# Running sum of squares for the RMS norm: division of the accumulation between GpSimd and VectorE in the raw Bass AdaLN + ternary FFN kernel

A Trainium2 kernel in raw Bass, reviewed for correctness before it was run.

## The reference

~~~python
import numpy as np
import jax
import jax.numpy as jnp
def _softmax(x, axis=-1):
    return jax.nn.softmax(x, axis=axis)
def _gelu(x):
    return jax.nn.gelu(x, approximate=True)
def _silu(x):
    return jax.nn.silu(x)
def _sigmoid(x):
    return jax.nn.sigmoid(x)
def _layernorm(x, axis=-1, eps=1e-05):
    m = jnp.mean(x, axis=axis, keepdims=True)
    v = jnp.var(x, axis=axis, keepdims=True)
    return (x - m) / jnp.sqrt(v + eps)
def _scatter_add(tgt, idx, src, axis=0):
    return tgt.at[idx].add(src)
def _segment_sum(src, seg, n):
    return jax.ops.segment_sum(src, seg, n)
kernel_name = 'mk_adaln_ffn_d1_seqx_r4_b4e9ee'
def setup_inputs(seed: int=0):
    np.random.seed(seed)
    _w = jnp.asarray
    def _rec_inputs():
        import jax
        import jax.numpy as jnp
        _rk = jax.random.key(seed)
        x = -8.015e-05 + 0.9999 * jax.random.normal(jax.random.fold_in(_rk, 1), (32, 64, 512), jnp.float32)
        _lenS = 64 - jax.random.randint(jax.random.fold_in(_rk, 7), (32,), 0, max(1, 64 // 4) + 1, jnp.int32)
        _lenS2 = 64 - jax.random.randint(jax.random.fold_in(_rk, 8), (32,), 0, max(1, 64 // 4) + 1, jnp.int32)
        cond_1024 = 0.00191187 + 0.999416 * jax.random.normal(jax.random.fold_in(_rk, 11), (32, 256), jnp.float32)
        return (x, cond_1024)
    x, cond_1024 = _rec_inputs()
    def _L0_cond_setup():
        import jax, jax.numpy as jnp
        import numpy as np
        B, N, V_DIM, Q_DIM = (64, 100, 512, 256)
        key = jax.random.key(seed)
        k1, k2, k3, k4 = jax.random.split(key, 4)
        v = jax.random.normal(k1, (B, N, V_DIM), dtype=jnp.float32)
        q = jax.random.normal(k2, (B, Q_DIM), dtype=jnp.float32)
        W3 = jax.random.normal(k3, (Q_DIM, V_DIM), dtype=jnp.float32) * (1.0 / np.sqrt(Q_DIM))
        b3 = jnp.zeros((V_DIM,), dtype=jnp.float32)
        W2 = jax.random.normal(k4, (V_DIM, V_DIM), dtype=jnp.float32) * (1.0 / np.sqrt(V_DIM))
        b2 = jnp.zeros((V_DIM,), dtype=jnp.float32)
        return {'v': v, 'q': q, 'W3': W3, 'b3': b3, 'W2': W2, 'b2': b2}
    _L0_cond_all = _L0_cond_setup()
    _L0_cond_in = {k: v for k, v in _L0_cond_all.items() if k in ('W3', 'b3', 'W2', 'b2')}
    del _L0_cond_all
    def _L0_ffn_setup():
        import jax, jax.numpy as jnp
        import numpy as np
        DIM = 512
        HIDDEN = 2048
        GROUP = 64
        def _ternary_weight(w, group_size):
            wb = w.astype(jnp.bfloat16)
            wg = wb.reshape(-1, group_size)
            scale = jnp.clip(jnp.mean(jnp.abs(wg), axis=-1, keepdims=True), 1e-08, None)
            q = jnp.clip(jnp.round(wg / scale), -1.0, 1.0)
            qs = (q * scale).reshape(w.shape).astype(w.dtype)
            return w + jax.lax.stop_gradient(qs - w)
        def _rms_norm(x):
            eps = jnp.asarray(jnp.finfo(x.dtype).eps, x.dtype)
            ms = jnp.mean(jnp.square(x), axis=-1, keepdims=True)
            return x * jax.lax.rsqrt(ms + eps)
        key = jax.random.key(seed)
        k_x, k_fc, k_proj = jax.random.split(key, 3)
        x = jax.random.normal(k_x, (4, 1024, DIM), dtype=jnp.float32)
        W_fc = jax.random.normal(k_fc, (HIDDEN, DIM), dtype=jnp.float32) / np.sqrt(DIM)
        W_proj = jax.random.normal(k_proj, (DIM, HIDDEN), dtype=jnp.float32) / np.sqrt(HIDDEN)
        return {'x': x, 'W_fc': W_fc, 'W_proj': W_proj}
    _L0_ffn_all = _L0_ffn_setup()
    _L0_ffn_in = {k: v for k, v in _L0_ffn_all.items() if k in ('W_fc', 'W_proj')}
    del _L0_ffn_all
    return {'x': x, 'cond_1024': cond_1024, 'L0_cond_W3': _L0_cond_in['W3'], 'L0_cond_b3': _L0_cond_in['b3'], 'L0_cond_W2': _L0_cond_in['W2'], 'L0_cond_b2': _L0_cond_in['b2'], 'L0_ffn_W_fc': _L0_ffn_in['W_fc'], 'L0_ffn_W_proj': _L0_ffn_in['W_proj']}
def reference(x, cond_1024, L0_cond_W3, L0_cond_b3, L0_cond_W2, L0_cond_b2, L0_ffn_W_fc, L0_ffn_W_proj):
    import jax
    import jax.numpy as jnp
    def _L0_cond_ref(v, q, W3, b3, W2, b2):
        import jax, jax.numpy as jnp
        import numpy as np
        B, N, V_DIM, Q_DIM = (64, 100, 512, 256)
        q_emb = jax.nn.relu(q @ W3 + b3)
        n = v.shape[1]
        v_sum = jnp.sum(v, axis=1, keepdims=True)
        x = (n * v + v_sum) * q_emb[:, None, :]
        return jax.nn.relu(x @ W2 + b2)
    def _L0_ffn_ref(x, W_fc, W_proj):
        import jax, jax.numpy as jnp
        import numpy as np
        DIM = 512
        HIDDEN = 2048
        GROUP = 64
        def _ternary_weight(w, group_size):
            wb = w.astype(jnp.bfloat16)
            wg = wb.reshape(-1, group_size)
            scale = jnp.clip(jnp.mean(jnp.abs(wg), axis=-1, keepdims=True), 1e-08, None)
            q = jnp.clip(jnp.round(wg / scale), -1.0, 1.0)
            qs = (q * scale).reshape(w.shape).astype(w.dtype)
            return w + jax.lax.stop_gradient(qs - w)
        def _rms_norm(x):
            eps = jnp.asarray(jnp.finfo(x.dtype).eps, x.dtype)
            ms = jnp.mean(jnp.square(x), axis=-1, keepdims=True)
            return x * jax.lax.rsqrt(ms + eps)
        w1 = _ternary_weight(W_fc, GROUP)
        h = jnp.einsum('bsd,hd->bsh', x, w1)
        h = jnp.square(jax.nn.relu(h))
        hn = _rms_norm(h)
        w2 = _ternary_weight(W_proj, GROUP)
        return jnp.einsum('bsh,dh->bsd', hn, w2)
    x = x + _L0_ffn_ref(_L0_cond_ref(x, cond_1024, L0_cond_W3, L0_cond_b3, L0_cond_W2, L0_cond_b2), L0_ffn_W_fc, L0_ffn_W_proj)
    return x
_drawn_inputs = setup_inputs
def setup_inputs(seed=0):
    import zlib
    import numpy as np
    out = dict(_drawn_inputs(seed))
    spreads = {'L0_cond_b3': (0.0, 0.1), 'L0_cond_b2': (0.0, 0.1)}
    factors = {}
    for name, (base, spread) in spreads.items():
        noise = np.random.default_rng([zlib.crc32(name.encode()), seed]).standard_normal(out[name].shape)
        drawn = base * np.exp(spread * noise) if base else spread * noise
        out[name] = jnp.asarray(drawn.astype(out[name].dtype))
    for name, factor in factors.items():
        out[name] = (out[name] * factor).astype(out[name].dtype)
    return out
~~~

## The kernel before

This version passed the check below.

~~~python
from contextlib import ExitStack
import concourse.bass as bass
from concourse import mybir
ALU = mybir.AluOpType
ACT = mybir.ActivationFunctionType
AX = mybir.AxisListType
F32 = mybir.dt.float32
F32R = mybir.dt.float32r
BF16 = mybir.dt.bfloat16
P = 128
BANK = 512
TERN_GROUP = 64
MIN_SCALE = 1e-8
RMS_EPS = 2.0 ** -23
RAW_RING = 3
READ_RING = 3
RING = 2
ACC_RING = 3
SQ_RING = 2
AHEAD = 2
QUAD = 32
WARM_UP = 5
def wait(engine, semaphore, count):
    if count > 0:
        engine.wait_ge(semaphore, count)
def adaln_ffn(
    nc: bass.Bass,
    x: bass.AP,
    cond: bass.AP,
    w_q: bass.AP,
    b_q: bass.AP,
    w_v: bass.AP,
    b_v: bass.AP,
    w_fc: bass.AP,
    w_proj: bass.AP,
    out: bass.AP,
):
    BATCHES, N, D = x.shape
    Q = cond.shape[1]
    H = w_fc.shape[0]
    GROUPS = BATCHES * N // BANK
    TT = BANK // P
    KD = D // P
    KQ = Q // P
    HJ = H // P
    GB = BANK // N
    SG = 2 * BANK // TERN_GROUP
    UNITS = GROUPS * KD
    TILES = GROUPS * HJ
    assert D == BANK and GROUPS == 4 and TT == 4 and KD == 4
    def fc_pair(a):
        return w_fc[2 * a * P:2 * (a + 1) * P, :].rearrange("(i p) d -> p i d", p=P), 2 * a
    def proj_pair(c, a):
        return (w_proj[2 * a * P:2 * (a + 1) * P, c * BANK:(c + 1) * BANK].rearrange("(i p) h -> p i h", p=P),
                HJ + KD * c + 2 * a)
    PAIRS = []
    for c in range(HJ // TT):
        PAIRS += [fc_pair(2 * c), fc_pair(2 * c + 1), proj_pair(c, 0), proj_pair(c, 1)]
    def ready_pairs(at):
        return [first for _, first in PAIRS].index(at // 2 * 2) + 1
    SUMS_AT = 2
    STEP_AT_UNIT = {0: 0, 1: 1, 3: 2, 4: 3, 5: 4, 7: 5, 8: 6, 9: 7, 11: 8, 12: 9, 13: 10, 15: 11}
    STEP_AT_TILE = {1: 12, 3: 13, 5: 14, 7: 15}
    KEEP_AT_TILE = {8: 14, 9: 15}
    x_rows = x.rearrange("b n d -> (b n) d").rearrange("(g t p) d -> g p t d", p=P, t=TT)
    out_rows = out.rearrange("b n d -> (b n) d").rearrange("(g t p) d -> g t p d", p=P, t=TT)
    with ExitStack() as ctx:
        def sb(name, shape, dt):
            return ctx.enter_context(nc.sbuf_tensor(name, shape, dt))
        def psum(name, shape, dt):
            return ctx.enter_context(nc.psum_tensor(name, shape, dt))
        def sem(name):
            return ctx.enter_context(nc.semaphore(name))
        sum_mat = sb("sum_mat", [P, P], F32)
        ident_f = sb("ident_f", [P, P], F32)
        ones = sb("ones", [P, 1], F32)
        bq_t = sb("bq_t", [P, KD], F32)
        bv_t = sb("bv_t", [P, KD], F32)
        q_t = sb("q_t", [P, KD, BATCHES], F32)
        wv_sb = sb("wv_sb", [P, KD, D], F32)
        x_sb = sb("x_sb", [P, TT, D], F32)
        x1_t = sb("x1_t", [P, RING, KD, BANK], F32)
        h0_f = sb("h0_f", [P, RING, BANK], F32)
        h0_hi = sb("h0_hi", [P, KD, GROUPS * BANK], F32R)
        h0_lo = sb("h0_lo", [P, KD, GROUPS * BANK], F32R)
        w_t = sb("w_t", [P, 2 * HJ, BANK], F32R)
        raw = sb("raw", [P, RAW_RING, 2 * BANK], F32)
        w_abs = sb("w_abs", [P, READ_RING, 2 * BANK], BF16)
        w_sign = sb("w_sign", [P, READ_RING, 2 * BANK], BF16)
        w_scale = sb("w_scale", [P, RING, 2 * BANK], BF16)
        w_tern = sb("w_tern", [P, RING, 2 * BANK], BF16)
        w_turned = sb("w_turned", [P, 2 * TT, P], BF16)
        abs_sum = sb("abs_sum", [P, SG], F32)
        scale = sb("scale", [P, RING, SG], BF16)
        with nc.sbuf_tensor("x_odd", [P, TT, D], F32) as x_odd:
            pass
        y_split = sb("y_split", [P, 2 * RING, BANK], F32R)
        mean_sq = sb("mean_sq", [P, TT], F32)
        root = sb("root", [P, TT], F32)
        rstd = sb("rstd", [P, TT], F32)
        wq_sb = x1_t[:, 1, 0:KQ, :]
        cond_sb = h0_f[0:BATCHES, 0, 0:Q]
        cond_t = h0_f[:, 1, 0:KQ * BATCHES].rearrange("p (k b) -> p k b", k=KQ)
        y_hi = y_split[:, 0:RING, :]
        y_lo = y_split[:, RING:2 * RING, :]
        x_of = [x_sb[:], x_odd[:]]
        x_res = x_sb
        rstd0 = h0_f[:, 0, 0:TT]
        rsq = h0_f[:, 0, TT:2 * TT]
        half = h0_f[:, 0, 2 * TT:3 * TT]
        quad_mat = h0_f[:, 1, 0:P]
        part_sq = h0_f[:, 0, P:P + BANK // QUAD]
        o_sb = x1_t[:, 0]
        relu_y = x1_t[:, 1, 0:RING, :]
        y = x1_t[:, 1, RING:2 * RING, :]
        y_sq = wv_sb[:, 0:SQ_RING, :]
        sq_acc = wv_sb[:, SQ_RING, :]
        ps_out = psum("ps_out", [P, TT, BANK], F32)
        ps_acc = psum("ps_acc", [P, ACC_RING, BANK], F32)
        ps_x = psum("ps_x", [P, BANK], F32)
        ps_sq = ps_x[:, 0:BANK // QUAD]
        ident_ready = sem("ident_ready")
        consts_ready = sem("consts_ready")
        quad_made = sem("quad_made")
        cleared = sem("cleared")
        cond_loaded = sem("cond_loaded")
        wq_loaded = sem("wq_loaded")
        bias_loaded = sem("bias_loaded")
        wv_loaded = [sem(f"wv_loaded{i}") for i in range(KD)]
        x0_loaded = [sem(f"x0_loaded{t}") for t in range(TT)]
        x_loaded = [sem(f"x_loaded{i}") for i in range(2)]
        res_loaded = sem("res_loaded")
        raw_loaded = [sem(f"raw_loaded{i}") for i in range(RAW_RING)]
        condt_done = sem("condt_done")
        condt_ready = sem("condt_ready")
        q_done = sem("q_done")
        q_ready = sem("q_ready")
        xt_done = sem("xt_done")
        x1_ready = sem("x1_ready")
        h0_done = sem("h0_done")
        h0_relued = sem("h0_relued")
        h0_hi_done = sem("h0_hi_done")
        h0_split = sem("h0_split")
        abs_ready = sem("abs_ready")
        sign_ready = sem("sign_ready")
        sum_ready = sem("sum_ready")
        scale_ready = sem("scale_ready")
        spread_ready = sem("spread_ready")
        masked = sem("masked")
        picked = sem("picked")
        tern_ready = sem("tern_ready")
        turned = sem("turned")
        wt_ready = sem("wt_ready")
        hid_done = sem("hid_done")
        relued = sem("relued")
        y_ready = sem("y_ready")
        sq_ready = sem("sq_ready")
        sq_added = sem("sq_added")
        hi_done = sem("hi_done")
        split = sem("split")
        projected = sem("projected")
        tile_summed = sem("tile_summed")
        sq_summed = sem("sq_summed")
        part_summed = sem("part_summed")
        mean_ready = sem("mean_ready")
        root_ready = sem("root_ready")
        newton = sem("newton")
        rstd_ready = sem("rstd_ready")
        finished = sem("finished")
        stored = sem("stored")
        block = ctx.enter_context(nc.Block())
        def projected_at(v):
            g, j = v // HJ, v % HJ
            return (tile_summed, TT * (g + 1)) if j == HJ - 1 else (projected, (HJ - 1) * g + j + 1)
        def add_squares(engine, v):
            g, j = v // HJ, v % HJ
            engine.wait_ge(sq_ready, v + 1)
            if j == 1:
                wait(engine, part_summed, g)
                engine.tensor_tensor(sq_acc[:], y_sq[:, (v - 1) % SQ_RING, :], y_sq[:, v % SQ_RING, :], ALU.add
                                     ).then_inc(sq_added, 2)
            else:
                engine.wait_ge(sq_added, v)
                engine.tensor_tensor(sq_acc[:], sq_acc[:], y_sq[:, v % SQ_RING, :], ALU.add).then_inc(sq_added, 1)
        @block.sync
        def _(sp):
            def load_pair(i):
                wait(sp, sign_ready, i - RAW_RING + 1)
                sp.dma_start(raw[:, i % RAW_RING, :].rearrange("p (i w) -> p i w", i=2), PAIRS[i][0]
                             ).then_inc(raw_loaded[i % RAW_RING], 16)
            def turn_pair(i):
                sp.wait_ge(tern_ready, i + 1)
                wait(sp, wt_ready, i)
                sp.dma_start_transpose(out=w_turned[:], in_=w_tern[:, i % RING, :]).then_inc(turned, 16)
            def load_wv(i):
                cols = slice(i * P, (i + 1) * P)
                sp.dma_start(wv_sb[:, :, cols], w_v[:, cols].rearrange("(k p) d -> p k d", p=P)
                             ).then_inc(wv_loaded[i], 16)
            def load_x(g):
                wait(sp, xt_done, KD * (g - 1))
                sp.dma_start(x_of[g % 2], x_rows[g]).then_inc(x_loaded[g % 2], 16)
            def load_res(g):
                if g == 0:
                    sp.wait_ge(xt_done, KD * (GROUPS - 1))
                else:
                    sp.wait_ge(finished, TT * g)
                sp.dma_start(x_res[:], x_rows[g]).then_inc(res_loaded, 16)
            sp.dma_start(cond_sb, cond).then_inc(cond_loaded, 16)
            for t in range(TT):
                sp.dma_start(x_sb[:, t, :], x_rows[0, :, t, :]).then_inc(x0_loaded[t], 16)
            load_wv(0)
            load_pair(0)
            load_wv(1)
            load_pair(1)
            load_wv(2)
            load_wv(3)
            load_pair(2)
            load_x(1)
            load_pair(3)
            for i in range(len(PAIRS)):
                if i + RAW_RING + 1 < len(PAIRS):
                    load_pair(i + RAW_RING + 1)
                turn_pair(i)
                if i == 0:
                    load_x(2)
                if i == 3:
                    load_x(3)
                if i == 9:
                    load_res(0)
            for g in range(GROUPS):
                for t in range(TT):
                    sp.wait_ge(finished, TT * g + t + 1)
                    sp.dma_start(out_rows[g, t], o_sb[:, t, :]).then_inc(stored, 16)
                if g + 1 < GROUPS:
                    load_res(g + 1)
            sp.wait_ge(stored, 16 * TT * GROUPS)
        @block.tensor
        def _(pe):
            def sum_x_block(g, t, k):
                return pe.matmul(ps_out[:, k, t * P:(t + 1) * P], x_of[g % 2][:, t, k * P:(k + 1) * P], sum_mat[:],
                                 start=True, stop=True)
            def sum_x(g):
                pe.wait_ge(x_loaded[g % 2], 16 * ((g + 1) // 2))
                pe.wait_ge(x1_ready, KD * g)
                for k in range(KD):
                    for t in range(TT):
                        last = sum_x_block(g, t, k)
                    last.then_inc(xt_done, 1)
            def make_h0(u):
                g, m = u // KD, u % KD
                if g == 0:
                    pe.wait_ge(wv_loaded[m], 16)
                wait(pe, h0_relued, u - ACC_RING + 1)
                for k in range(KD):
                    if m == 0:
                        pe.wait_ge(x1_ready, KD * g + k + 1)
                    last = pe.matmul(ps_acc[:, u % ACC_RING, :], wv_sb[:, k, m * P:(m + 1) * P], x1_t[:, g % RING, k, :],
                                     start=(k == 0), stop=(k == KD - 1))
                last.then_inc(h0_done, 1)
            def hidden(v):
                g, j = v // HJ, v % HJ
                if v < ACC_RING:
                    pe.wait_ge(h0_relued, UNITS + v - ACC_RING + 1)
                else:
                    pe.wait_ge(relued, v - ACC_RING + 1)
                if g == 0 and j % 2 == 0:
                    pe.wait_ge(wt_ready, ready_pairs(j))
                if j == 0:
                    pe.wait_ge(h0_split, KD * (g + 1))
                for k in range(KD):
                    for part in (h0_hi, h0_lo):
                        last = pe.matmul(ps_acc[:, (UNITS + v) % ACC_RING, :], w_t[:, j, k * P:(k + 1) * P],
                                         part[:, k, g * BANK:(g + 1) * BANK],
                                         start=(k == 0 and part is h0_hi), stop=(k == KD - 1 and part is h0_lo))
                last.then_inc(hid_done, 1)
            def project_tile(v, t):
                g, j = v // HJ, v % HJ
                w = w_t[:, HJ + j, :]
                if j == 0:
                    wait(pe, finished, TT * (g - 1) + t + 1)
                for part in (y_hi, y_lo):
                    last = pe.matmul(ps_out[:, t, :], part[:, v % RING, t * P:(t + 1) * P], w,
                                     start=(j == 0 and part is y_hi), stop=(j == HJ - 1 and part is y_lo))
                if j == HJ - 1:
                    last.then_inc(tile_summed, 1)
                return last
            def project(v):
                g, j = v // HJ, v % HJ
                if g == 0 and j % TT == 0:
                    pe.wait_ge(wt_ready, ready_pairs(HJ + KD * (j // TT) + 2))
                pe.wait_ge(split, v + 1)
                for t in range(TT):
                    last = project_tile(v, t)
                if j < HJ - 1:
                    last.then_inc(projected, 1)
            def project_last_two():
                pe.wait_ge(split, TILES - 1)
                project_tile(TILES - 2, 0)
                project_tile(TILES - 2, 1)
                pe.wait_ge(split, TILES)
                project_tile(TILES - 1, 0)
                project_tile(TILES - 1, 1)
                for t in range(2, TT):
                    project_tile(TILES - 2, t)
                    project_tile(TILES - 1, t)
            def sum_squares(g):
                if g == GROUPS - 1:
                    pe.wait_ge(sq_added, HJ * (g + 1))
                    for t in range(TT):
                        last = pe.matmul(ps_sq[:, t:t + 1], sq_acc[:, t * P:(t + 1) * P], ones[:], start=True, stop=True)
                    last.then_inc(sq_summed, 1)
                    return
                pe.wait_ge(quad_made, 2 * P // QUAD)
                pe.wait_ge(part_summed, g + 1)
                pe.matmul(ps_sq, quad_mat, part_sq[:], start=True, stop=True).then_inc(sq_summed, 1)
            pe.wait_ge(ident_ready, 1)
            for i in range(WARM_UP):
                pe.matmul(ps_acc[:, 1, 0:P], ident_f[:], ident_f[:], start=True, stop=True)
            pe.wait_ge(cond_loaded, 16)
            for k in range(KQ):
                last = pe.transpose(ps_acc[:, 0, k * BATCHES:(k + 1) * BATCHES], cond_sb[:, k * P:(k + 1) * P],
                                    ident_f[0:BATCHES, 0:BATCHES])
            last.then_inc(condt_done, 1)
            pe.wait_ge(consts_ready, 1)
            for t in range(TT):
                if t == TT // 2:
                    pe.wait_ge(condt_ready, 1)
                    pe.wait_ge(wq_loaded, 16)
                    for m in range(KD):
                        for k in range(KQ):
                            last = pe.matmul(ps_x[:, m * BATCHES:(m + 1) * BATCHES], wq_sb[:, k, m * P:(m + 1) * P],
                                             cond_t[:, k, :], start=(k == 0), stop=(k == KQ - 1))
                    last.then_inc(q_done, 1)
                pe.wait_ge(x0_loaded[t], 16)
                for k in range(KD):
                    last = sum_x_block(0, t, k)
                    if t == TT - 1:
                        last.then_inc(xt_done, 1)
            for u in range(UNITS):
                if u % KD == SUMS_AT and u // KD + 1 < GROUPS:
                    sum_x(u // KD + 1)
                make_h0(u)
            for v in range(AHEAD):
                hidden(v)
            for v in range(TILES - 4):
                hidden(v + AHEAD)
                if v % HJ == HJ - 1:
                    sum_squares(v // HJ)
                project(v)
            hidden(TILES - 2)
            hidden(TILES - 1)
            project(TILES - 4)
            project(TILES - 3)
            sum_squares(GROUPS - 1)
            project_last_two()
        @block.vector
        def _(dve):
            def grouped(a):
                return a.rearrange("p (s w) -> p s w", w=TERN_GROUP)
            def sum_pair(i):
                dve.wait_ge(abs_ready, i + 1)
                wait(dve, scale_ready, i)
                dve.tensor_reduce(abs_sum[:], grouped(w_abs[:, i % READ_RING, :]), AX.X, ALU.add).then_inc(sum_ready, 1)
                dve.wait_ge(sum_ready, i + 1)
                wait(dve, spread_ready, i - RING + 1)
                dve.tensor_scalar(scale[:, i % RING, :], abs_sum[:], 0.5 / TERN_GROUP, MIN_SCALE,
                                  ALU.mult, ALU.max).then_inc(scale_ready, 1)
            def ternary_pair(i):
                mask = w_abs[:, i % READ_RING, :]
                dve.wait_ge(spread_ready, i + 1)
                dve.tensor_tensor(mask, mask, w_scale[:, i % RING, :], ALU.is_gt).then_inc(masked, 1)
                dve.wait_ge(masked, i + 1)
                dve.wait_ge(sign_ready, i + 1)
                dve.tensor_tensor(mask, mask, w_sign[:, i % READ_RING, :], ALU.mult).then_inc(picked, 1)
                dve.wait_ge(picked, i + 1)
                wait(dve, turned, 16 * (i - RING + 1))
                dve.tensor_tensor(w_tern[:, i % RING, :], mask, w_scale[:, i % RING, :], ALU.mult).then_inc(tern_ready, 1)
            def step(i):
                if i + 1 < len(PAIRS):
                    sum_pair(i + 1)
                ternary_pair(i)
            def scale_x(g, k):
                dve.wait_ge(xt_done, KD * g + k + 1)
                wait(dve, h0_done, KD * (g - 1))
                x1 = x1_t[:, g % RING, k, :].rearrange("p (b n) -> p b n", n=N)
                dve.tensor_tensor(x1, ps_out[:, k, :].rearrange("p (b n) -> p b n", n=N),
                                  q_t[:, k, g * GB:(g + 1) * GB].rearrange("p (b o) -> p b o", o=1).to_broadcast([P, GB, N]),
                                  ALU.mult).then_inc(x1_ready, 1)
            def round_h0(u):
                g, m = u // KD, u % KD
                dve.wait_ge(h0_relued, u + 1)
                dve.tensor_copy(h0_hi[:, m, g * BANK:(g + 1) * BANK], h0_f[:, u % RING, :]).then_inc(h0_hi_done, 1)
            def split_y(v):
                dve.wait_ge(y_ready, v + 1)
                if v >= RING:
                    dve.wait_ge(*projected_at(v - RING))
                dve.tensor_copy(y_hi[:, v % RING, :], y[:, v % RING, :]).then_inc(hi_done, 1)
                dve.wait_ge(hi_done, v + 1)
                dve.tensor_tensor(y_lo[:, v % RING, :], y[:, v % RING, :], y_hi[:, v % RING, :], ALU.subtract).then_inc(split, 1)
            def sum_parts(g):
                dve.wait_ge(sq_added, HJ * (g + 1))
                wait(dve, sq_summed, g)
                dve.tensor_reduce(part_sq[:], sq_acc.rearrange("p (j b) -> p j b", b=QUAD), AX.X, ALU.add,
                                  apply_transpose=True).then_inc(part_summed, 1)
            def inverse_root(g):
                dve.wait_ge(sq_summed, g + 1)
                if g == GROUPS - 1:
                    dve.tensor_scalar(mean_sq[:], ps_sq[:, 0:TT], 1.0 / H, RMS_EPS, ALU.mult, ALU.add).then_inc(mean_ready, P // QUAD)
                for q in range(P // QUAD if g < GROUPS - 1 else 0):
                    rows = slice(q * QUAD, (q + 1) * QUAD)
                    dve.tensor_scalar(mean_sq[rows, :], ps_sq[rows, :].rearrange("p (t q) -> p q t", q=P // QUAD)[:, q, :],
                                      1.0 / H, RMS_EPS, ALU.mult, ALU.add).then_inc(mean_ready, 1)
                dve.wait_ge(root_ready, g + 1)
                dve.reciprocal(rstd0[:], root[:]).then_inc(newton, 1)
                dve.wait_ge(newton, 3 * g + 1)
                dve.tensor_tensor(rsq[:], rstd0[:], rstd0[:], ALU.mult).then_inc(newton, 1)
                dve.wait_ge(newton, 3 * g + 2)
                dve.scalar_tensor_tensor(out=half[:], in0=mean_sq[:], scalar=-0.5, in1=rsq[:], op0=ALU.mult,
                                         op1=ALU.mult).then_inc(newton, 1)
                dve.wait_ge(newton, 3 * g + 3)
                dve.scalar_tensor_tensor(out=rstd[:], in0=half[:], scalar=1.5, in1=rstd0[:], op0=ALU.add,
                                         op1=ALU.mult).then_inc(rstd_ready, 1)
            def finish(g):
                dve.wait_ge(rstd_ready, g + 1)
                dve.wait_ge(res_loaded, 16 * (g + 1))
                wait(dve, stored, 16 * TT * g)
                for t in range(TT):
                    dve.wait_ge(tile_summed, TT * g + t + 1)
                    dve.scalar_tensor_tensor(out=o_sb[:, t, :], in0=ps_out[:, t, :], scalar=rstd[:, t:t + 1],
                                             in1=x_res[:, t, :], op0=ALU.mult, op1=ALU.add).then_inc(finished, 1)
            dve.wait_ge(condt_done, 1)
            dve.tensor_copy(cond_t, ps_acc[:, 0, 0:KQ * BATCHES].rearrange("p (k b) -> p k b", k=KQ)).then_inc(condt_ready, 1)
            for k in range(KD):
                dve.wait_ge(q_ready, k + 1)
                scale_x(0, k)
            sum_pair(0)
            for u in range(UNITS):
                g, m = u // KD, u % KD
                if u > 0:
                    round_h0(u - 1)
                if g + 1 < GROUPS and m == SUMS_AT:
                    for k in range(KD):
                        scale_x(g + 1, k)
                if u in STEP_AT_UNIT:
                    step(STEP_AT_UNIT[u])
            round_h0(UNITS - 1)
            for v in range(TILES):
                if v % HJ == AHEAD - 1 and v >= HJ:
                    inverse_root(v // HJ - 1)
                    finish(v // HJ - 1)
                if v == TILES - 2:
                    add_squares(dve, TILES - 1)
                split_y(v)
                if v % HJ == HJ - 1 and v < TILES - 1:
                    sum_parts(v // HJ)
                if v in STEP_AT_TILE:
                    step(STEP_AT_TILE[v])
            inverse_root(GROUPS - 1)
            finish(GROUPS - 1)
        @block.scalar
        def _(act):
            def read_pair(i):
                act.wait_ge(raw_loaded[i % RAW_RING], 16 * (i // RAW_RING + 1))
                wait(act, tern_ready, i - READ_RING + 1)
                act.activation(w_abs[:, i % READ_RING, :], raw[:, i % RAW_RING, :], ACT.Abs, scale=2.0).then_inc(abs_ready, 1)
                act.activation(w_sign[:, i % READ_RING, :], raw[:, i % RAW_RING, :], ACT.Sign).then_inc(sign_ready, 1)
            def spread_pair(i):
                act.wait_ge(scale_ready, i + 1)
                wait(act, tern_ready, i - RING + 1)
                act.activation(w_scale[:, i % RING, :].rearrange("p (s w) -> p s w", w=TERN_GROUP),
                               scale[:, i % RING, :].rearrange("p (s o) -> p s o", o=1).to_broadcast([P, SG, TERN_GROUP]),
                               ACT.Copy).then_inc(spread_ready, 1)
            def keep_pair(i):
                at = PAIRS[i][1]
                act.wait_ge(turned, 16 * (i + 1))
                if at < HJ:
                    act.activation(w_t[:, at:at + 2, :].rearrange("p i w -> p (i w)"),
                                   w_turned[:].rearrange("p b w -> p (b w)"), ACT.Copy).then_inc(wt_ready, 1)
                else:
                    c, first = (at - HJ) // KD, (at - HJ) % KD * P
                    act.activation(w_t[:, HJ + TT * c:HJ + TT * (c + 1), first:first + 2 * P].rearrange("p j (i w) -> p i j w", i=2),
                                   w_turned[:].rearrange("p (i j) w -> p i j w", i=2), ACT.Copy).then_inc(wt_ready, 1)
            def step(i):
                if i > 1:
                    keep_pair(i - 2)
                if i + 2 < len(PAIRS):
                    read_pair(i + 2)
                if i + 1 < len(PAIRS):
                    spread_pair(i + 1)
            def relu_h0(u):
                m = u % KD
                act.wait_ge(h0_done, u + 1)
                wait(act, h0_split, u - RING + 1)
                act.activation(h0_f[:, u % RING, :], ps_acc[:, u % ACC_RING, :], ACT.Relu, bias=bv_t[:, m:m + 1]
                               ).then_inc(h0_relued, 1)
            def hidden_tile(v):
                act.wait_ge(hid_done, v + 1)
                act.activation(relu_y[:, v % RING, :], ps_acc[:, (UNITS + v) % ACC_RING, :], ACT.Relu).then_inc(relued, 1)
                act.wait_ge(relued, v + 1)
                wait(act, split, v - RING + 1)
                act.activation(y[:, v % RING, :], relu_y[:, v % RING, :], ACT.Square).then_inc(y_ready, 1)
                act.wait_ge(y_ready, v + 1)
                wait(act, sq_added, v - SQ_RING + 1)
                act.activation(y_sq[:, v % SQ_RING, :], y[:, v % RING, :], ACT.Square).then_inc(sq_ready, 1)
            def take_root(g):
                act.wait_ge(mean_ready, P // QUAD * (g + 1))
                act.activation(root[:], mean_sq[:], ACT.Sqrt).then_inc(root_ready, 1)
            act.dma_start(bq_t[:], b_q.rearrange("(m p) -> p m", p=P), allow_slow_non_contiguous=True).then_inc(bias_loaded, 16)
            act.dma_start(wq_sb[:], w_q.rearrange("(k p) d -> p k d", p=P)).then_inc(wq_loaded, 16)
            act.dma_start(bv_t[:], b_v.rearrange("(m p) -> p m", p=P), allow_slow_non_contiguous=True).then_inc(bias_loaded, 16)
            act.wait_ge(consts_ready, 1)
            act.activation(root[:, 0:1], ones[:], ACT.Sqrt)
            act.wait_ge(bias_loaded, 32)
            act.wait_ge(q_done, 1)
            for m in range(KD):
                act.activation(q_t[:, m, :], ps_x[:, m * BATCHES:(m + 1) * BATCHES], ACT.Relu,
                               bias=bq_t[:, m:m + 1]).then_inc(q_ready, 1)
            read_pair(0)
            read_pair(1)
            spread_pair(0)
            for u in range(UNITS):
                if u > 0:
                    relu_h0(u - 1)
                if u in STEP_AT_UNIT:
                    step(STEP_AT_UNIT[u])
            relu_h0(UNITS - 1)
            for v in range(TILES):
                if v % HJ == AHEAD - 1 and v >= HJ:
                    take_root(v // HJ - 1)
                hidden_tile(v)
                if v in STEP_AT_TILE:
                    step(STEP_AT_TILE[v])
                if v in KEEP_AT_TILE:
                    keep_pair(KEEP_AT_TILE[v])
            take_root(GROUPS - 1)
        @block.gpsimd
        def _(pool):
            def rest_of_h0(u):
                g, m = u // KD, u % KD
                cols = slice(g * BANK, (g + 1) * BANK)
                pool.wait_ge(h0_hi_done, u + 1)
                pool.tensor_tensor(h0_lo[:, m, cols], h0_f[:, u % RING, :], h0_hi[:, m, cols], ALU.subtract).then_inc(h0_split, 1)
            pool.memset(ident_f[:], 0.0).then_inc(cleared, 1)
            pool.wait_ge(cleared, 1)
            pool.affine_select(out=ident_f[:], in_=ident_f[:], compare_op=ALU.not_equal, fill=1.0, base=0,
                               pattern=[[-1, P]], channel_multiplier=1).then_inc(ident_ready, 1)
            pool.memset(sum_mat[:], 0.0).then_inc(cleared, 1)
            pool.memset(ones[:], 1.0).then_inc(cleared, 1)
            pool.wait_ge(cleared, 3)
            for b in range(P // N):
                pool.memset(sum_mat[b * N:(b + 1) * N, b * N:(b + 1) * N], 1.0).then_inc(cleared, 1)
            pool.wait_ge(cleared, 3 + P // N)
            pool.affine_select(out=sum_mat[:], in_=sum_mat[:], compare_op=ALU.not_equal, fill=float(N + 1), base=0,
                               pattern=[[-1, P]], channel_multiplier=1).then_inc(consts_ready, 1)
            for u in range(UNITS):
                rest_of_h0(u)
            pool.wait_ge(h0_split, UNITS)
            pool.memset(quad_mat, 0.0).then_inc(quad_made, 1)
            for r in range(2 * P // QUAD - 1):
                pool.wait_ge(quad_made, r + 1)
                pool.affine_select(out=quad_mat, in_=quad_mat, compare_op=ALU.not_equal, fill=1.0,
                                   base=QUAD * (r + 1) - P, pattern=[[-1, P]], channel_multiplier=1).then_inc(quad_made, 1)
            for v in range(TILES - 1):
                if v % HJ > 0:
                    add_squares(pool, v)
_INS = ['x', 'cond_1024', 'L0_cond_W3', 'L0_cond_b3', 'L0_cond_W2', 'L0_cond_b2', 'L0_ffn_W_fc', 'L0_ffn_W_proj']
_OUTS = [((32, 64, 512), 'float32')]
def kernel(**inputs):
    import numpy as _np
    import concourse.bacc as _bacc
    from concourse import mybir as _mybir
    from concourse.bass_utils import run_bass_kernel_spmd as _run
    nc = _bacc.Bacc("TRN2", target_bir_lowering=False, num_devices=1)
    arrays, args = {}, []
    for name in _INS:
        a = _np.ascontiguousarray(inputs[name])
        arrays[f"in_{name}_dram"] = a
        args.append(nc.dram_tensor(f"in_{name}_dram", a.shape, _mybir.dt.from_np(a.dtype), kind="ExternalInput").ap())
    for i, (shape, dtype) in enumerate(_OUTS):
        dt = _mybir.dt.from_np(_np.dtype(dtype))
        args.append(nc.dram_tensor(f"out_{i}_dram", shape, dt, kind="ExternalOutput").ap())
    adaln_ffn(nc, *args)
    r = _run(nc, [arrays], core_ids=[0])
    return r.results[0]["out_0_dram"]
~~~

## The change

The RMS norm needs the sum of h⁴ over all 2048 hidden features, built up tile by tile in `sq_acc` from the two-slot ring `y_sq`. GpSimd did almost all of these adds; two-input elementwise work is about twice as slow there. The change puts each add on VectorE directly after `split_y(v)`, where its input is nearly ready. Only tile `TILES - 2` stays on GpSimd, and VectorE still adds the last tile.

~~~diff
--- before.py
+++ after.py
@@ -450,8 +450,10 @@
                     finish(v // HJ - 1)
                 if v == TILES - 2:
                     add_squares(dve, TILES - 1)
                 split_y(v)
+                if v % HJ > 0 and v < TILES - 2:
+                    add_squares(dve, v)
                 if v % HJ == HJ - 1 and v < TILES - 1:
                     sum_parts(v // HJ)
                 if v in STEP_AT_TILE:
                     step(STEP_AT_TILE[v])
@@ -559,11 +561,9 @@
             for r in range(2 * P // QUAD - 1):
                 pool.wait_ge(quad_made, r + 1)
                 pool.affine_select(out=quad_mat, in_=quad_mat, compare_op=ALU.not_equal, fill=1.0,
                                    base=QUAD * (r + 1) - P, pattern=[[-1, P]], channel_multiplier=1).then_inc(quad_made, 1)
-            for v in range(TILES - 1):
-                if v % HJ > 0:
-                    add_squares(pool, v)
+            add_squares(pool, TILES - 2)
 _INS = ['x', 'cond_1024', 'L0_cond_W3', 'L0_cond_b3', 'L0_cond_W2', 'L0_cond_b2', 'L0_ffn_W_fc', 'L0_ffn_W_proj']
 _OUTS = [((32, 64, 512), 'float32')]
 def kernel(**inputs):
     import numpy as _np
~~~

## The check

The check is the build for the chip, then a run in the instruction-level simulator with its race detector on. The run must end, and the outputs must be finite and agree with the reference within bounds. The ways it can end:

A. it passes
B. a data race: two accesses to the same memory (SBUF, PSUM or DRAM) that nothing orders, a PSUM bank conflict among them
C. a semaphore race: a wait that different increments can meet, or an increment or clear that is not ordered with a wait and can change what the wait sees
D. deadlock or hang: instructions wait on each other for ever, whether the build finds the cycle, the simulator stops, or the run times out
E. NaN or inf turns up in an output or on the way
F. wrong values: finite, but they differ from the reference by more than the check allows
G. a read of memory that was never written or still holds another tile's data, or an access out of bounds
H. the build refuses the kernel: no space, an operand or instruction that the hardware rules do not allow, or a check of the builder such as low-precision accumulation
I. the chip stops the program with an error

## The review, before the run

Sizes: HJ = 16, GROUPS = 4, UNITS = 16, TILES = 64, and every ring in question has 2 slots.

**Counts on `sq_added`.** In each group the j = 1 add gives +2 and j = 2..15 give +1, so the total is 16 and after the add of tile v the count is v+1. VectorE covers j > 0 for v < 62, GpSimd covers 62, and VectorE covers 63. Each add with j ≥ 2 waits `sq_added` ≥ v, so the handovers at 62 and 63 are strictly ordered. No wait can be met by the wrong increment.

**Deadlock.** After `split_y(v)`, VectorE waits `sq_ready` ≥ v+1. ScalarE's square for v needs `sq_added` ≥ v-1, which VectorE gave in trip v-2, or in trip v-1 where tile v-2 has j = 0 and no add. At v = 62, `add_squares(dve, 63)` needs three things:
- `split` ≥ 62, given in trip 61.
- `sq_added` ≥ 62, given in trip 61.
- GpSimd's add of 62, whose waits are met.

PE issues `hidden(62)` and `hidden(63)` before `project(60)`. In trips 1, 3, 5 and 7 the add precedes `step`, and ScalarE's `hidden_tile` precedes its own `step`. No cycle.

**`y_sq` and `sq_acc`.**
- Slot reuse is held by `wait(act, sq_added, v - SQ_RING + 1)`.
- `sum_parts` waits for 16(g+1).
- The next group's first add waits `part_summed` ≥ g.
- Both buffers lie over `wv_sb`. PE's last reads of it come before `hid_done`, which ScalarE waits for before `sq_ready`. Safe.

**PSUM `ps_sq`.** PE writes it after `part_summed` or `sq_added`, both of which follow VectorE's earlier reads. Safe.

**`h0_f`, reused as scratch.** This place deserves the least trust. `part_sq = h0_f[:, 0, P:P + BANK // QUAD]` is columns 128..143 of slot 0, and VectorE writes it in `sum_parts`. GpSimd's `rest_of_h0(14)` reads all 512 columns of `h0_f[:, 14 % 2, :]`, the same slot.

Before the change, GpSimd made the increments that `dve.wait_ge(sq_added, HJ * (g + 1))` waits for. It made them after `pool.wait_ge(h0_split, UNITS)`, so that wait also proved the reads of `h0_f` finished.

Now the first 16 counts come from VectorE itself, and the wait says nothing about GpSimd. What else could carry `h0_split` ≥ 15 to VectorE before `sum_parts(0)` in trip 15:
- ScalarE: the last `wait(act, h0_split, u - RING + 1)` is at u = 15 and asks for 14. It covers `rest_of_h0(0..13)` only.
- PE: `pe.wait_ge(h0_split, KD * (g + 1))` asks for 4 at `hidden(0)` and 8 at `hidden(16)`. It asks for 16 only at `hidden(48)`.
- PE: `pe.wait_ge(quad_made, 2 * P // QUAD)` does follow all GpSimd reads, but it sits in `sum_squares(0)`. That call also waits for `part_summed`, so it comes after the write.
- VectorE: `sq_summed` is waited at count 0 for g = 0, which is no wait.

So GpSimd's read in `rest_of_h0(14)` and VectorE's first write of `part_sq` have no semaphore path between them. In time they are some fifteen tiles apart, so values would come out right. A detector that follows semaphore order should still report the pair.

`rstd0`, `rsq` and `half` also lie in slot 0. `inverse_root(0)` waits `sq_summed` ≥ 1, which lies behind `quad_made`, so they are ordered. Later `sum_parts` calls follow that too. `quad_mat` is in slot 1 and is written by GpSimd itself after `h0_split` ≥ 16.

**Operands and numerics.** The fp32 SBUF `tensor_tensor` add was already used on VectorE for tile 63. The order of addition is unchanged, and every slot is written before it is read.

Chances: A 16, B 76, C 2, D 3, E 0.5, F 1, G 0.5, H 0.5, I 0.5.

Forecast: B.

## The result

The version failed with a data race.

~~~text
RaceCondition: Single-core race (core 0)
WRITE(h0_f) without proper synchronization with prior op READ(h0_f) which is Pool instruction #27, but this WRITE is only synchronized with Pool instructions through #26.
Prior Instruction I-3222 :  PL TensorTensor wait:S[h0_hi_done]>=15 out=[dt.float32r@h0_lo_set+5632:[[8192, 128], [1, 512]]] in=[dt.float32@h0_f_set:[[1024, 128], [1, 512]], dt.float32r@h0_hi_set+5632:[[8192, 128], [1, 512]]] op=AluOpType.subtract  update:S[h0_split]++1
Current Instruction I-1992 : DVE TensorReduce wait:S[sq_added]>=16 out=[dt.float32@h0_f_set+128:[[1024, 128], [1, 16]]] in=[dt.float32@wv_sb_set+1024:[[2048, 128], [32, 16], [1, 32]]] op=AluOpType.add axis=AxisListType.X apply_transpose=True  update:S[part_summed]++1
~~~

## The repair

A later version passed the same check. Against the failing version:

~~~diff
--- before.py
+++ after.py
@@ -398,6 +398,7 @@
                 dve.wait_ge(hi_done, v + 1)
                 dve.tensor_tensor(y_lo[:, v % RING, :], y[:, v % RING, :], y_hi[:, v % RING, :], ALU.subtract).then_inc(split, 1)
             def sum_parts(g):
+                dve.wait_ge(h0_split, UNITS)
                 dve.wait_ge(sq_added, HJ * (g + 1))
                 wait(dve, sq_summed, g)
                 dve.tensor_reduce(part_sq[:], sq_acc.rearrange("p (j b) -> p j b", b=QUAD), AX.X, ALU.add,
~~~

## Why

**The fault.** `part_sq = h0_f[:, 0, P:P + BANK // QUAD]` is scratch inside slot 0 of `h0_f`, in columns 128 to 143. VectorE writes it in `sum_parts`. GpSimd reads the whole of that slot in `rest_of_h0(u)` for every even u. In the failing version no semaphore path leads from the last even read, u = 14, to the first write.

**The message identifies both accesses.**
- The prior op waits `S[h0_hi_done]>=15`. Its line is `pool.wait_ge(h0_hi_done, u + 1)`, so u = 14, with g = 3 and m = 2.
- Its output offset in `h0_lo` is 2 · 2048 + 3 · 512 = 5632, as printed. Its input is `h0_f` at offset 0, which is slot 14 % 2 = 0.
- The current op writes `h0_f` at offset 128 with 16 columns and waits `S[sq_added]>=16`. That is `HJ * (g + 1)` with g = 0, so it is `sum_parts(0)`.

**Why the wait used to order them.** Before the change GpSimd made all 16 counts of group 0. It made them after `pool.wait_ge(h0_split, UNITS)`, which asks for all 16 subtractions. `dve.wait_ge(sq_added, HJ * (g + 1))` therefore also told VectorE that GpSimd had finished the subtractions that read `h0_f`. The code states this nowhere; it came from which engine did the adds.

**Why it no longer does.** With `if v % HJ > 0 and v < TILES - 2:`, VectorE itself makes those 16 counts. The same wait now looks only at VectorE's own work. The latest that VectorE still knows of GpSimd's subtractions reaches it through ScalarE. `wait(act, h0_split, u - RING + 1)` at u = 15 asks for 14, which covers `rest_of_h0(0)` to `rest_of_h0(13)`. `round_h0(15)` then waits on `h0_relued`. The tool says the write is synchronised "only" through #26 while the read is #27, which agrees with being one subtraction short. The other waits on `h0_split` or `quad_made` do not close the gap in time. PE asks for 16 only at `hidden(48)`, and `sum_squares(0)` comes after the write, because it also waits for `part_summed`.

**The repair.** It is one line, `dve.wait_ge(h0_split, UNITS)`, at the head of `sum_parts`. `h0_split` rises by one in each of the 16 calls of `rest_of_h0`, so 16 means that every read of `h0_f` in `rest_of_h0` has completed, u = 14 included. It cannot block for ever. The subtractions need only `h0_hi_done`, and VectorE's last increment of that is `round_h0(UNITS - 1)`, which stands before the tile loop.

This is a cure: a true order now stands between the read and the write. The line is needed only for g = 0; in the calls for g = 1 and 2 it is already met. The repair contains no unrelated line, and the moved adds stay on VectorE.

**What is not settled.** The detector stopped the failing version, so its output values were never compared. How the tool numbers Pool instructions is not shown either. The explanation rests on the offsets and semaphore values in the message.

## On a chip

Nothing in the program enforces the order. If GpSimd lagged so far that `rest_of_h0(14)` were still reading when VectorE reached `sum_parts(0)`, up to 16 columns of `h0_lo` for m = 2 of group 3 could be computed from square sums and the results could be silently wrong. The Trainium skill's architecture overview counts unsynchronised access by independent engines as a real hazard; the code puts sixteen tile trips of VectorE work before the write, so actual harm looks unlikely, but no chip run is shown.

## The review in hindsight

The review forecast B and named the exact pair: `rest_of_h0(14)` reading slot 0 of `h0_f` and the first write of `part_sq`. Two steps decided it. It asked what else the old `sq_added` wait had proved beyond the sums being complete. It then listed every remaining route for `h0_split` with its count, and found that ScalarE's last wait asks for 14 where 15 is needed. The tool's "only synchronized with Pool instructions through #26" agrees with that count.

One sentence goes further than its support: "so values would come out right". The distance in trips was counted, but GpSimd's finishing time was not bounded by any line, and the run stopped before any value was compared.

## What to carry to other kernels

When work moves from one engine to another, list every buffer the old engine had finished with by the time it gave its increments. Each wait on that semaphore may have been ordering those buffers as well as the named result. A wait whose counts all come from the waiting engine itself proves nothing about other engines beyond what that engine had already waited for. For scratch laid over an earlier buffer, find the last read and the last write of each slot by each engine and count whether a wait reaches that exact trip; a ring wait can stop short of the last ones, as 14 of 16 did here.
